# A change to a kernel

A Trainium2 kernel in raw Bass. Each change is traced through the code before it is run; then its result is given, and at the end why.

## The inputs

The reference program's inputs, by name, type and shape:

~~~text
L0_attn_a_x: float32 [2, 1024, 128]
L0_attn_a_w_qkv: float32 [384, 128]
L0_attn_a_w_proj: float32 [128, 128]
L0_attn_a_b_proj: float32 [128]
L0_attn_a_lambda_q1: float32 [4]
L0_attn_a_lambda_k1: float32 [4]
L0_attn_a_lambda_q2: float32 [4]
L0_attn_a_lambda_k2: float32 [4]
L0_attn_a_sub_norm_w: float32 [8]
L0_attn_b_Wq: float32 [128, 128]
L0_attn_b_Wk: float32 [128, 128]
L0_attn_b_Wv: float32 [128, 128]
L0_attn_b_Wo: float32 [128, 128]
L0_attn_b_bo: float32 [128]
L0_ffn_centroids: float32 [64, 128]
L0_ffn_expert_biases: float32 [64]
L0_ffn_Ws_up: float32 [128, 64]
L0_ffn_Ws_down: float32 [64, 128]
L0_ffn_W_up: float32 [64, 128, 64]
L0_ffn_W_down: float32 [64, 64, 128]
~~~

## The kernel

This version passes the check below. Parts that the changes do not touch are left out, as marked.

~~~python
from contextlib import ExitStack
import numpy as np
import concourse.bass as bass
from concourse import mybir
F32 = mybir.dt.float32
F32R = mybir.dt.float32r
BF16 = mybir.dt.bfloat16
ALU = mybir.AluOpType
ACT = mybir.ActivationFunctionType
AX_X = mybir.AxisListType.X
P = 128
BATCH, SEQ, DIM = 2, 1024, 128
NT = BATCH * SEQ // P
TB = SEQ // P
TOK = BATCH * SEQ
BANK = 512
NCH = TOK // BANK
SHIFTS = 4 * BANK // P
# ... lines 19 to 22 left out
R = 4
GPB = SUBS // R
NG = BATCH * GPB
# ... lines 26 to 53 left out
PAIRS = E // 2
FULL = PAIRS // 2
WIDES = FULL + 1
LAG = 4
FPLACES = 4
HPLACES = LAG + 1
ZSLOTS = 3
# ... lines 61 to 71 left out
ITEM = max_pass_items()
def max_slots():
# ... lines 74 to 76 left out
    before = [max((m for m in range(max(0, it - 3), it) if start[m] == start[it]), default=None) for it in range(len(ITEM))]
    return start, before
# ... lines 79 to 81 left out
def score_tiles():
    tiles = {}
    for g in range(-LEAD, NQ + 4):
        for p in range(R):
            if 0 <= g < NQ:
                tiles["score", g, p] = len(tiles)
            if p == 1 and output_at(g) is not None:
                tiles["out", output_at(g)] = len(tiles)
            if p == 1 and shift_at(g) is not None:
                tiles["shift", shift_at(g)] = len(tiles)
    return tiles
TILE = score_tiles()
# ... lines 94 to 104 left out
UP_PARTS = 2 * UP_PIECES
D_ITEM = ring_order([("qk", j, c) for c in range(NCH) for j in range(2)])
SIDE = {
    NQ - 11: [("heads_T", 0)], NQ - 10: [("proj", 0), ("stats", ("f", 0))], NQ - 9: [("norm", ("f", 0))],
    NQ - 7: [("x_T", ("f", 0))], NQ - 6: [("affinity", 0)], NQ - 5: [("top", 0)], NQ - 4: [("sum", 0)], NQ - 2: [("gate_T", 0)],
    (0, 2): [("heads_T", 1)], (0, 4): [("proj", 1), ("stats", ("f", 1))], (0, 6): [("norm", ("f", 1))],
    (0, 8): [("x_T", ("f", 1))], (0, 9): [("affinity", 1)], (0, 10): [("top", 1)], (0, 12): [("sum", 1)],
    (0, 14): [("heads", 1)], (0, 15): [("gate_T", 1)],
# ... lines 113 to 124 stand in the diff
for n, b in ((2, 0), (4, 1)):
    c, f = 2 * b + 1, 2 * b + NCH
    also((n, 5), ("y_T", n - 1), ("stats", ("b", c)))
    also((n, 7), ("norm", ("b", c)))
    also((n, 9), ("x_T", ("b", c)))
    also((n, 10), ("gram", b))
    also((n, 11), ("gram_k", b))
    also((n, 12), ("q_k", b))
    also((n, 13), ("energy", b))
    also((n, 14), ("soft_exp", b), ("soft_mix", b))
    also((n, 15), ("mix_T", b))
    also((n, 16), ("v_mix", b))
    also((n + 1, 0), ("v_all", 2 * b), ("v_all", 2 * b + 1), ("mix_out", b))
# ... lines 138 to 159 stand in the diff
    n, w = divmod(g, WIDES)
    return n * FULL + min(w, FULL)
def is_full(g):
    return g % WIDES < FULL
DVE_SIDE = ("proj", "stats", "norm", "y_T", "out_b", "top", "sum")
POOL_SIDE = ("stats", "x_T", "affinity", "top", "sum", "heads")
POOL_BUSY = 6
def works(where, stages):
    return any(st[0] in stages for st in SIDE.get(where, ()))
def low_on_pool(g):
    here = divmod(g + 1, WIDES)
    if not POOL_BUSY <= g < 2 * NCH * WIDES - 5:
        return False
    if works(here, POOL_SIDE) or works(here, ("norm",)) or works(divmod(g + 2, WIDES), ("norm",)):
        return False
    return (works(here, DVE_SIDE) or here[1] % 3 == 0)
# ... lines 176 to 182 stand in the diff
TAIL_SIDE = [st for st, late in SIDE_ITEMS if not late]
TAIL_ITEMS = sum(not late for _, late in SIDE_ITEMS)
FREED_DVE = ring_order([st for st, late in SIDE_ITEMS if st[0] in BY_DVE or not late])
# ... lines 186 to 192 stand in the diff
        bank.append(4 + n % 3 if n < wide else 3 if n == wide else bank[n - 4])
    bank[TILE["out", 2 * NG - 1]] = DOWN_BANK
    before = [max((m for m in range(max(0, n - 8), n) if bank[m] == bank[n]), default=None) for n in range(len(TILE))]
# ... lines 196 to 205 stand in the diff
                 w_q, w_k, w_v, w_o, b_o, cent, e_bias, ws_up, ws_down, w_up, w_down, out):
    ctx = ExitStack()
    with ctx:
        used = {}
        def sb(name, shape, dt=F32, where=ctx):
            used[where] = used.get(where, 0) + int(np.prod(shape[1:])) * (2 if dt == BF16 else 4)
            return where.enter_context(nc.sbuf_tensor(name, shape, dt))
        def sem(name):
            return ctx.enter_context(nc.semaphore(name))
        X = sb("X", [P, NT, DIM])
        XC = sb("XC", [P, NT, DIM])
        SQ = sb("SQ", [P, NT, DIM])
        XT = sb("XT", [P, TOK])
# ... lines 219 to 223 left out
        WSUL = sb("WSUL", [P, P], F32R); WSDL = sb("WSDL", [P, DIM], F32R)
        WUH = sb("WUH", [P, E * F], F32R); WDH = sb("WDH", [P, PAIRS * DIM], F32R)
        WSUH = sb("WSUH", [P, P], F32R); WSDH = sb("WSDH", [P, DIM], F32R)
        ident = sb("ident", [P, P]); identb = sb("identb", [P, P], BF16)
# ... lines 228 to 242 left out
        O = XT[:].rearrange("p (g t v) -> p g t v", g=NG, t=TB)
# ... lines 244 to 247 left out
        PARTS = sb("PARTS", [P, BATCH, 3, 2, SEQ], BF16, where=prep)
# ... lines 249 to 252 left out
        PR = sb("PR", [P, PRING, R, BANK], where=attn)
# ... lines 254 to 256 left out
        OTS = sb("OTS", [P, 2, BANK], where=attn)
# ... lines 258 to 261 left out
        KA = sb("KA", [P, 2, R // 2, BANK], BF16, where=attn)
        NEGMAX = sb("NEGMAX", [P, 2, SHIFTS], where=attn); SHR = sb("SHR", [P, SHIFTS], where=attn)
# ... lines 264 to 266 left out
        HF = sb("HF", [P, FPLACES, 2, BANK])
        HH = sb("HH", [P, HPLACES, 2, BANK], F32R); HL = sb("HL", [P, HPLACES, 2, BANK], F32R)
        YS = sb("YS", [P, BANK])
# ... lines 270 to 277 left out
        XH = sb("XH", [P, TOK], F32R); XL = sb("XL", [P, TOK], F32R)
        CWT = sb("CWT", [E, BANK]); GATE = sb("GATE", [P, GSLOTS, 2, BANK])
# ... lines 280 to 283 left out
        PS = ctx.enter_context(nc.psum_tensor("PS", [P, 8, BANK], F32))
        q_stack = nc.dram_tensor("q_stack", (NG, R, HD_A, SLOTS, SEQ), BF16, kind="Internal").ap()
        k_stack = nc.dram_tensor("k_stack", (NG, R, HD_A, SLOTS, SEQ), BF16, kind="Internal").ap()
        gate_d = nc.dram_tensor("gate_d", (2 * NCH, E, BANK), F32, kind="Internal").ap()
        mixed_d = nc.dram_tensor("mixed_d", (BATCH, S0, HD_B, HEADS_B, S1), F32, kind="Internal").ap()
# ... lines 289 to 298 left out
        st_w = [sem(f"st_w{b}") for b in range(BATCH)]
# ... lines 300 to 309 left out
        side_full, side_act, side_dve = sem("side_full"), sem("side_act"), sem("side_dve")
# ... lines 311 to 313 left out
        xh_ok, xl_ok = sem("xh_ok"), sem("xl_ok")
# ... lines 315 to 318 left out
        hh_ok, hl_ok, hl_pool, down_ok = sem("hh_ok"), sem("hl_ok"), sem("hl_pool"), sem("down_ok")
        y_evac = sem("y_evac")
        blk_ok, en_in, en_exp, mix_in = (sem(n) for n in ("blk_ok", "en_in", "en_exp", "mix_in"))
        mix_w = [sem(f"mix_w{b}") for b in range(BATCH)]
        mix_r = [sem(f"mix_r{b}") for b in range(BATCH)]
        stored = sem("stored")
        def evacuated(item):
            if item in FREED_DVE:
                return side_dve, FREED_DVE[item] + 1
            return side_act, FREED_ACT[item] + 1
        def part_of(part, j, c):
            return PARTS[:, c // 2, part, j, c % 2 * BANK:(c % 2 + 1) * BANK]
# ... lines 331 to 343 left out
        def _(sp):
            x_rows = x.rearrange("b (n p) c -> p (b n) c", p=P)
            def load_x(c):
                sp.dma_start(X[:, 4 * c:4 * c + 4, :], x_rows[:, 4 * c:4 * c + 4, :]).then_inc(ld_x[c], 16)
# ... lines 348 to 363 left out
            for part, made in enumerate((qk_hi, qk_mid)):
                for j in range(2):
                    sp.wait_ge(made, 2 * NCH // BATCH - 1 + j)
# ... lines 367 to 378 left out
            def load_max(u, g):
                for rp in range(R // 2):
                    if g == 0 and rp:
                        sp.wait_ge(qa_ld[0], MAX_LOADS // 2)
                    for h in range(2):
                        strips = slice(2 * STRIP * h, 2 * STRIP * (h + 1))
                        sp.dma_start(QA[strips, u, rp, :],
                                     q_stack[g, 2 * rp:2 * rp + 2].rearrange("r d c n -> (r d c) n")).then_inc(qa_ld[u], 16)
                        sp.dma_start(KA[strips, u, rp, :],
                                     k_stack[g, 2 * rp:2 * rp + 2, :, :, h * BANK:(h + 1) * BANK].rearrange("r d c n -> (r d c) n")
# ... lines 389 to 391 left out
            def load_up(part):
                es = slice(part * E // UP_PARTS, (part + 1) * E // UP_PARTS)
                sp.dma_start(RAWU[:].rearrange("d (e f) -> d e f", f=F)[:, es, :],
                             w_up[es, :, :].rearrange("e d f -> d e f")).then_inc(ld_up, 16)
            def shift_rows(s, half):
# ... lines 397 to 400 left out
                sp.dma_start(QB[SHIFT_SLOT:P:SLOTS, u, half * BANK:(half + 1) * BANK], SHT[:, half, :]).then_inc(sh_r, 16)
# ... lines 402 to 416 left out
                        sp.wait_ge(st_w[1], STACK_WRITES)
                if more:
                    sp.wait_ge(m_full, ITEM["max", QPG * s + QPG - 1, 1] + 1)
                    load_max(u, s + 2)
                if s < UP_PIECES:
                    for half in range(2):
                        load_up(2 * s + half)
# ... lines 424 to 432 stand in the diff
            write_gates(0)
            for n in range(2 * NCH):
                sp.wait_ge(gate_w, 16 * (n + 1))
                gates = gate_d[n].rearrange("(w u h) t -> w h u t", u=2, h=2)
                for w in range(FULL):
                    k = n * FULL + w
                    if k >= GSLOTS:
                        sp.wait_ge(hf_ok, k - GSLOTS + 1)
                    for h in range(2):
# ... lines 442 to 452 stand in the diff
            def link(ins):
                nsteps[0] += 1
                ins.then_inc(pool_step, 1)
                pool.wait_ge(pool_step, nsteps[0])
            link(nc.gpsimd.memset(ident[:], 0.0))
            nc.gpsimd.affine_select(out=ident[:], in_=ident[:], compare_op=ALU.not_equal, fill=1.0, base=0,
                                    pattern=[[-1, P]], channel_multiplier=1).then_inc(ident_ok, 1)
            pool.wait_ge(ident_ok, 1)
            nc.gpsimd.tensor_copy(identb[:], ident[:]).then_inc(identb_ok, 1)
# ... lines 462 to 467 left out
            def newton(r, t, v, done):
                link(nc.gpsimd.tensor_tensor(t, r, r, op=ALU.mult))
                link(nc.gpsimd.tensor_tensor(t, t, v, op=ALU.mult))
                link(nc.gpsimd.tensor_scalar(t, t, -0.5, 1.5, ALU.mult, ALU.add))
# ... lines 472 to 491 left out
            def split_up(k):
                cols = slice(k * BANK, (k + 1) * BANK)
                pool.wait_ge(ld_up, 16 * UP_PARTS // UP_PIECES * (k + 1))
                link(nc.gpsimd.tensor_tensor(WUH[:, cols], RAWU[:, cols], ZERO[:, 0:1].to_broadcast([P, BANK]), op=ALU.add))
                nc.gpsimd.tensor_tensor(WUL[:, cols], RAWU[:, cols], WUH[:, cols].bitcast(F32), op=ALU.subtract).then_inc(w_lo, 1)
# ... lines 497 to 501 left out
            def shift_parts(hs):
                pool.wait_ge(m_free, ITEM["max", TB * hs + TB - 1, 1] + 1)
                u = hs % 2
                top, rest = (t.rearrange("p (r t) -> p r t", r=R) for t in (NEGMAX[:, u, :], SHR[:]))
                nc.gpsimd.tensor_tensor(SHP[:, u, :, 0, :], top, ZERO[:].rearrange("p (r t) -> p r t", r=R), op=ALU.add).then_inc(sh_split, 1)
                pool.wait_ge(sh_split, (4 * hs + 1))
                nc.gpsimd.tensor_tensor(rest, top, SHP[:, u, :, 0, :], op=ALU.subtract).then_inc(sh_split, 1)
                pool.wait_ge(sh_split, (4 * hs + 2))
                nc.gpsimd.tensor_tensor(SHP[:, u, :, 1, :], rest, ZERO[:].rearrange("p (r t) -> p r t", r=R), op=ALU.add).then_inc(sh_split, 1)
# ... lines 511 to 521 left out
            link(nc.gpsimd.tensor_tensor(lam_p[:, :, 0:2], lam_p[:, :, 0:2], lam_p[:, :, 2:4], op=ALU.add))
            nc.gpsimd.tensor_tensor(lam_s[:], lam_p[:, :, 0], lam_p[:, :, 1], op=ALU.add).then_inc(lam_in, 1)
# ... lines 524 to 527 left out
            for n, (dst, src, hi) in enumerate(((WSUL, RAWSU, WSUH), (WSDL, RAWSD, WSDH))):
# ... lines 529 to 531 left out
            link(nc.gpsimd.tensor_scalar(neg_lam[:], neg_lam[:], -LAMBDA_INIT, None, ALU.add))
            def output(k):
# ... lines 534 to 540 left out
                nc.gpsimd.tensor_scalar(ORT[:], ORT[:], -1.0, 2.0, ALU.mult, ALU.add).then_inc(o_step, 1)
# ... lines 542 to 549 left out
                nc.gpsimd.tensor_tensor(O[:, k // 2, 4 * (k % 2):4 * (k % 2) + 4, :].rearrange("p t (h v) -> p (t h) v", v=VD),
                                        tm[:, :, 0, :], tm[:, :, 1, :], op=ALU.add).then_inc(o_done, 1)
            def heads_norm(k):
# ... lines 553 to 555 left out
                link(nc.gpsimd.tensor_tensor(rms_q[:, :, 0:4], rms_q[:, :, 0:4], rms_q[:, :, 4:8], op=ALU.add))
                link(nc.gpsimd.tensor_tensor(rms_q[:, :, 0:2], rms_q[:, :, 0:2], rms_q[:, :, 2:4], op=ALU.add))
                link(nc.gpsimd.tensor_tensor(rms_v[:], rms_q[:, :, 0], rms_q[:, :, 1], op=ALU.add))
                link(nc.gpsimd.tensor_scalar(rms_v[:], rms_v[:], 1.0 / VD, EPS_A, ALU.mult, ALU.add))
# ... lines 560 to 562 left out
                link(nc.gpsimd.tensor_scalar(rms_t[:], rms_t[:], -0.5, 1.5, ALU.mult, ALU.add))
# ... lines 564 to 572 left out
            for hs in range(1, 2 * NG):
# ... lines 574 to 581 left out
                if hs == 3:
                    pool.wait_ge(ln_xn, NCH)
                    nc.gpsimd.tensor_tensor(X[:], X[:], BPROJ[:].unsqueeze(1).to_broadcast([P, NT, DIM]), op=ALU.add).then_inc(xb_ok, 1)
# ... lines 585 to 588 left out
            def side(where):
                for stage, arg in SIDE.get(where, ()):
                    if stage == "heads":
                        heads(arg)
                    elif stage == "x_T" and arg[0] == "f":
                        cols = slice(chunk_of(arg) * BANK, (chunk_of(arg) + 1) * BANK)
                        pool.wait_ge(xh_ok, arg[1] + 1)
                        nc.gpsimd.tensor_tensor(XL[:, cols], XT[:, cols], XH[:, cols].bitcast(F32), op=ALU.subtract).then_inc(xl_ok, 1)
                    elif stage == "stats":
                        root_of(arg)
                    elif stage == "affinity":
                        pool.wait_ge(*evacuated(("affinity", arg)))
                        nc.gpsimd.tensor_tensor(BI, AFF, EBIAS[:].unsqueeze(1).to_broadcast([P, 4, E]), op=ALU.add).then_inc(bi_ok, 1)
                    elif stage == "top":
# ... lines 603 to 605 left out
                    elif stage == "sum":
                        pool.wait_ge(wrec_ok, arg + 1)
                        if arg:
                            pool.wait_ge(*evacuated(("gate_T", arg - 1)))
                        nc.gpsimd.tensor_tensor(CH, EX, wrec[:].unsqueeze(2).to_broadcast([P, 4, E]), op=ALU.mult).then_inc(ch_ok, 1)
                    elif stage == "x_T":
                        tiles = X[:, 4 * arg[1]:4 * arg[1] + 4, :]
                        pool.wait_ge(ln_xn, LN[arg] + 1)
                        nc.gpsimd.tensor_tensor(tiles, tiles, BO[:].unsqueeze(1).to_broadcast([P, 4, DIM]), op=ALU.add).then_inc(x_biased, 1)
            def low(g):
                pool.wait_ge(hh_ok, g + 1)
                if g >= HPLACES:
                    pool.wait_ge(down_ok, g - HPLACES + 1)
                k, f, u = g % HPLACES, g % FPLACES, 2 if is_full(g) else 1
                nc.gpsimd.tensor_tensor(HL[:, k, 0:u, :], HF[:, f, 0:u, :], HH[:, k, 0:u, :].bitcast(F32),
# ... lines 621 to 629 left out
            for g in range(2 * NCH * WIDES):
                n, w = divmod(g, WIDES)
# ... lines 632 to 636 left out
            if low_on_pool(2 * NCH * WIDES - 1):
                low(2 * NCH * WIDES - 1)
        @block.scalar
        def _(act):
            def evac(key, dst, src):
                n = A_ITEM[key]
                act.wait_ge(a_full, n + 1)
                nc.scalar.activation(dst, src(a_bank(n)), ACT.Copy).then_inc(a_free, 1)
            def transposed(c):
                evac(("xT", c), XT[:, c * BANK:(c + 1) * BANK], lambda n: PS[:, n, :])
# ... lines 647 to 650 left out
            def high_part(j, c):
                n = D_ITEM["qk", j, c]
                act.wait_ge(d_full, n + 1)
                nc.scalar.activation(part_of(0, j, c), PS[:, 4 + n % 4, :], ACT.Copy).then_inc(qk_hi, 1)
            def middle_part(j, c):
                n = D_ITEM["qk", j, c]
                act.wait_ge(qk_r1, n + 1)
                nc.scalar.activation(part_of(1, j, c), R1[:, n % 4, :], ACT.Copy).then_inc(qk_mid, 1)
# ... lines 659 to 661 left out
            def centroids():
                n = A_ITEM["centT"]
                act.wait_ge(a_full, n + 1)
                nc.scalar.activation(CT[:], PS[:, a_bank(n), 0:E], ACT.Copy)
                nc.scalar.activation(WVT[:], PS[:, a_bank(n), E:E + DIM], ACT.Copy).then_inc(a_free, 1)
# ... lines 667 to 692 left out
            nc.scalar.activation(WDH[:], RAWD[:], ACT.Copy).then_inc(w_hi, 1)
# ... lines 694 to 707 left out
            for dst, src in ((WSUH, RAWSU), (WSDH, RAWSD)):
                nc.scalar.activation(dst[:], src[:], ACT.Copy).then_inc(w_hi, 1)
            act.wait_ge(first_ld, FIRST_LOADS)
            act.wait_ge(st_w[0], STACK_WRITES)
            def exp_quad(s):
# ... lines 713 to 716 left out
                for p, r in enumerate(SCORE_ORDER):
# ... lines 718 to 722 left out
                    if p == 1 and output_at(s) is not None and output_at(s) < DVE_OUT:
                        copy_out(output_at(s))
            def evac_out(k):
# ... lines 726 to 728 left out
                nc.scalar.activation(OTS[:, k % 2, :], PS[:, 7, :], ACT.Copy).then_inc(o_evac, 1)
            def copy_out(k):
# ... lines 731 to 734 left out
                nc.scalar.activation(OSB[:, k % 2, :, :], PS[:, SCORE_BANK[n], :].rearrange("p (m v) -> p m v", v=STRIP)[:, :, 0:VD + 1],
                                     ACT.Copy).then_inc(out_ok, 1)
            def side_evac(item, dst, src, func=ACT.Copy):
                act.wait_ge(side_full, SIDE_ITEM[item] + 1)
                nc.scalar.activation(dst, src, func).then_inc(side_act, 1)
            def side(where, routing=False, mid=False):
                for item in SIDE.get(where, ()) if routing else side_work(where, mid):
                    stage, arg = item
                    bank = side_bank(item) if item in SIDE_ITEM else None
                    if routing and (stage != "affinity" or item in TAIL_SIDE):
                        continue
                    if item in TAIL_SIDE:
                        if stage == "affinity":
                            act.wait_ge(*evacuated(item))
                            nc.scalar.activation(EX, AFF, ACT.Exp, scale=-1.0).then_inc(ex_ok, 1)
                    elif stage == "heads_T":
                        side_evac(item, XT[:, arg * BANK:(arg + 1) * BANK], PS[:, bank, :])
                    elif stage == "x_T":
                        cols = slice(chunk_of(arg) * BANK, (chunk_of(arg) + 1) * BANK)
# ... lines 754 to 766 stand in the diff
                            continue
                        act.wait_ge(*evacuated(item))
                        act.wait_ge(ch_ok, arg)
                        nc.scalar.activation(EX, AFF, ACT.Sigmoid).then_inc(ex_ok, 1)
                    elif stage == "gate_T":
                        act.wait_ge(gate_w, 16 * arg)
                        side_evac(item, CWT[:], PS[0:E, bank, :])
# ... lines 774 to 776 left out
                    elif stage == "mix_T":
                        side_evac(item, MIX[:], PS[:, bank, 0:DIM])
                    elif stage == "v_all":
# ... lines 780 to 782 left out
                        side_evac(item, VP[:, :, h * (S1 // 2):(h + 1) * (S1 // 2)],
                                  PS[:, bank, :].rearrange("p (j i) -> p i j", i=S0))
                    elif stage == "mix_out":
                        act.wait_ge(*evacuated(("v_all", 2 * arg + 1)))
                        act.dma_start(mixed_d[arg].rearrange("i d a j -> (d a) i j"), VP[:]).then_inc(mix_w[arg], 16)
                    elif stage == "mix_back":
                        act.wait_ge(mix_w[arg], 16)
                        if arg:
                            act.wait_ge(*evacuated(("out_b", 1)))
                        act.dma_start(RT[:], mixed_d[arg].rearrange("i d a j -> (i d) (a j)")).then_inc(mix_r[arg], 16)
            def high(g):
                if g >= HPLACES:
                    act.wait_ge(down_ok, g - HPLACES + 1)
# ... lines 796 to 799 left out
                k, f, u = g % HPLACES, g % FPLACES, 2 if is_full(g) else 1
                nc.scalar.activation(HH[:, k, 0:u, :], HF[:, f, 0:u, :], ACT.Copy).then_inc(hh_ok, 1)
            def silu(g):
                act.wait_ge(z_full, g + 1)
                z = 2 * (g % ZSLOTS)
                if is_full(g):
                    nc.scalar.activation(PS[:, z:z + 2, :], PS[:, z:z + 2, :], ACT.Silu).then_inc(silu_ok, 1)
                    return
                if g >= FPLACES:
                    act.wait_ge(hh_ok, g - FPLACES + 1)
# ... lines 810 to 818 stand in the diff
            silu(0)
            silu(1)
            for g in range(2 * NCH * WIDES):
                n, w = divmod(g, WIDES)
                side((n, w))
                if g > 1:
                    silu(g)
                if n and w == LAG - 1:
                    chunk_sum(n - 1)
                side((n, w), mid=True)
                if g:
# ... lines 830 to 836 stand in the diff
            nsteps = [0]
            def link(ins):
                nsteps[0] += 1
                ins.then_inc(dve_step, 1)
                dve.wait_ge(dve_step, nsteps[0])
            def stats(key):
                n, c = LN[key], chunk_of(key)
                for t in range(4):
                    last = nc.vector.bn_stats(ln_st[:, n % 2, t, :], X[:, 4 * c + t, :])
# ... lines 846 to 849 left out
                nc.vector.tensor_scalar(ln_ve[:, n % 2, :], ln_mv[:, n % 2, :, 1], LN_EPS, None, ALU.add).then_inc(ln_var, 1)
            def norm(key):
                n, c = LN[key], chunk_of(key)
                dve.wait_ge(ln_r_ok, n + 1)
                for t in range(4):
                    last = nc.vector.tensor_scalar(XC[:, 4 * c + t, :], X[:, 4 * c + t, :], ln_mv[:, n % 2, t, 0:1],
# ... lines 856 to 874 left out
            for c in range(NCH):
                dve.wait_ge(ld_x[c], 16)
                stats(("a", c))
                if 1 <= c <= 2:
                    norm(("a", c - 1))
            rest(0, 0)
            norm(("a", 2))
# ... lines 882 to 886 left out
            norm(("a", 3))
            dve.wait_ge(ident_ok, 1)
            link(nc.vector.tensor_reduce(T8[:], ident[:].rearrange("p (a d) -> p d a", d=HD_B), axis=AX_X, op=ALU.add))
            link(nc.vector.tensor_reduce(H16[:], ident[:].rearrange("p (a d) -> p a d", d=HD_B), axis=AX_X, op=ALU.add))
# ... lines 891 to 895 left out
            def max_quad(s):
                for key in quad_items(s):
                    if key[2] == 0 and shift_at(s) is not None:
# ... lines 899 to 910 left out
                if not quad_items(s) and shift_at(s) is not None:
# ... lines 912 to 930 left out
            def gated(g):
# ... lines 932 to 934 left out
                if g >= FPLACES:
                    dve.wait_ge(hh_ok, g - FPLACES + 1)
                    dve.wait_ge(hl_ok, lows_before(g - FPLACES + 1, False))
                    dve.wait_ge(hl_pool, lows_before(g - FPLACES + 1, True))
                nc.vector.tensor_tensor(HF[:, k, :, :], PS[:, z:z + 2, :], GATE[:, h % GSLOTS, :, :], op=ALU.mult).then_inc(hf_ok, 1)
            def low(g):
                if g >= HPLACES:
                    dve.wait_ge(down_ok, g - HPLACES + 1)
                dve.wait_ge(hh_ok, g + 1)
                k, f, u = g % HPLACES, g % FPLACES, 2 if is_full(g) else 1
                nc.vector.tensor_tensor(HL[:, k, 0:u, :], HF[:, f, 0:u, :], HH[:, k, 0:u, :].bitcast(F32),
                                        op=ALU.subtract).then_inc(hl_ok, 1)
            def side(where):
                for item in SIDE.get(where, ()):
                    stage, arg = item
                    bank = side_bank(item) if item in SIDE_ITEM else None
                    if item in FREED_DVE:
                        dve.wait_ge(side_full, SIDE_ITEM[item] + 1)
                    if item in TAIL_SIDE and stage == "heads_T":
                        nc.vector.tensor_copy(XT[:, arg * BANK:(arg + 1) * BANK], PS[:, bank, :]).then_inc(side_dve, 1)
                    elif item in TAIL_SIDE and stage == "x_T":
                        cols = slice(chunk_of(arg) * BANK, (chunk_of(arg) + 1) * BANK)
                        nc.vector.tensor_copy(XT[:, cols], PS[:, bank, :])
                        nc.vector.tensor_copy(XH[:, cols], PS[:, bank, :]).then_inc(xh_ok, 1)
                        dve.wait_ge(xh_ok, arg[1] + 1)
                        dve.sem_inc(side_dve, 1)
                    elif item in TAIL_SIDE and stage == "affinity":
                        nc.vector.tensor_copy(AFF, PS[:, bank, 0:4 * E].rearrange("p (t e) -> p t e", e=E)).then_inc(side_dve, 1)
                    elif item in TAIL_SIDE and stage == "gate_T":
                        nc.vector.tensor_copy(CWT[:], PS[0:E, bank, :]).then_inc(side_dve, 1)
                    elif stage in ("proj", "out_b"):
                        tiles = X[:, 4 * arg:4 * arg + 4, :].rearrange("p t c -> p (t c)")
                        if stage == "proj":
                            dve.wait_ge(xb_ok, 1)
# ... lines 969 to 977 stand in the diff
                        dve.wait_ge(*evacuated(before))
                        stats(arg)
                    elif stage == "norm":
                        norm(arg)
                    elif stage == "top":
                        if isinstance(where, int):
                            dve.wait_ge(ex_ok, arg + 1)
                            link(nc.vector.tensor_scalar(EX, EX, 1.0, None, ALU.add))
# ... lines 986 to 994 left out
                    elif stage == "sum":
                        dve.wait_ge(picked, arg + 1)
                        link(nc.vector.tensor_reduce(wsum[:], EX, axis=AX_X, op=ALU.add))
                        link(nc.vector.tensor_scalar(wsum[:], wsum[:], 1e-8, None, ALU.add))
                        nc.vector.reciprocal(wrec[:], wsum[:]).then_inc(wrec_ok, 1)
                    elif stage == "gram":
                        nc.vector.tensor_copy(GRAM[:], PS[:, bank, 0:DIM]).then_inc(side_dve, 1)
                    elif stage == "gram_k":
                        nc.vector.tensor_copy(GK[:], PS[:, bank, 0:DIM]).then_inc(side_dve, 1)
                    elif stage == "q_k":
# ... lines 1005 to 1007 left out
                        nc.vector.tensor_reduce(QKR[:], QK[:].rearrange(by_head, d=HD_B), axis=AX_X, op=ALU.add).then_inc(side_dve, 1)
                    elif stage == "energy":
                        link(nc.vector.tensor_reduce(en_m[:], PS[:, bank, 0:HEADS_B], axis=AX_X, op=ALU.max))
                        nc.vector.tensor_scalar(EN[:], PS[:, bank, 0:HEADS_B], en_m[:], None, ALU.subtract).then_inc(side_dve, 1)
                        dve.wait_ge(*evacuated(item))
                        dve.sem_inc(en_in, 1)
                    elif stage == "soft_mix":
                        dve.wait_ge(en_exp, arg + 1)
                        link(nc.vector.tensor_reduce(en_s[:], EN[:], axis=AX_X, op=ALU.add))
# ... lines 1017 to 1021 left out
                    elif stage == "v_mix":
                        nc.vector.tensor_copy(VMIX[:].rearrange("p (d a) -> p a d", a=HEADS_B),
                                              PS[:, bank, 0:DIM].rearrange("p (a d) -> p a d", d=HD_B)).then_inc(side_dve, 1)
# ... lines 1025 to 1033 left out
            for g in range(2 * NCH * WIDES):
                n, w = divmod(g, WIDES)
# ... lines 1036 to 1040 left out
            if not low_on_pool(2 * NCH * WIDES - 1):
                low(2 * NCH * WIDES - 1)
            side((2 * NCH, 0))
        @block.tensor
        def _(pe):
            mm = nc.tensor.matmul
            def ring(key, items, full, free, put):
# ... lines 1048 to 1050 left out
                put(a_bank(n) if items is A_ITEM else 4 + n % 4).then_inc(full, 1)
            def transposes(tiles):
                def put(n):
                    for j, t in enumerate(tiles):
                        last = nc.tensor.transpose(PS[:, n, j * P:j * P + t.shape[0]], t, ident[0:t.shape[0], 0:t.shape[0]])
                    return last
                return put
            def warm(times):
                for _ in range(times):
                    mm(PS[:, 7, :], identb[:], ONES[:, 0:BANK], start=True, stop=True)
# ... lines 1061 to 1066 left out
            def chunk(w, c):
                return lambda n: mm(PS[:, n, :], w, XT[:, c * BANK:(c + 1) * BANK], start=True, stop=True)
# ... lines 1069 to 1082 left out
            def values(c):
# ... lines 1084 to 1088 left out
                tokens(XT, WT[:, 2, :], c)(a_bank(n)).then_inc(a_full, 1)
            def centroids():
# ... lines 1091 to 1093 left out
                nc.tensor.transpose(PS[:, a_bank(n), 0:E], CENT[:], ident[0:E, 0:E])
                nc.tensor.transpose(PS[:, a_bank(n), E:E + DIM], WB[:, 2, :], ident[:]).then_inc(a_full, 1)
# ... lines 1096 to 1117 left out
            def m_items(which):
                for key in which:
                    it = ITEM[key]
                    e = MAX_SLOT[it]
                    if MAX_BEFORE[it] is not None:
# ... lines 1123 to 1127 left out
                    if hs == 0:
                        strip = slice(STRIP * r, STRIP * (r + 1))
                        for h in range(2):
                            last = mm(PS[:, e + h, :], QB[strip, 0, nt * P:(nt + 1) * P],
                                      KB[strip, 0, h * BANK:(h + 1) * BANK], start=True, stop=True)
# ... lines 1133 to 1152 left out
            def bank_free(n):
                before = TILE_BEFORE[n]
                if before is not None:
                    kind, *at = TILE_NAME[before]
# ... lines 1157 to 1164 left out
            def scores(s, p):
# ... lines 1166 to 1175 left out
                strip = slice(STRIP * r, STRIP * (r + 1))
                mm(PS[:, SCORE_BANK[n], :], KB[strip, u, mt * P:(mt + 1) * P],
                   QB[strip, u, half * BANK:(half + 1) * BANK], start=True, stop=True).then_inc(s_full, 1)
            def out_tile(k):
# ... lines 1180 to 1182 left out
                for j in range(4):
                    last = nc.tensor.transpose(PS[:, SCORE_BANK[n], j * P:(j + 1) * P], OTS[:, k % 2, j * P:(j + 1) * P], ident[:])
                last.then_inc(s_full, 1)
            def weighted_values(s, h):
# ... lines 1187 to 1196 left out
                cols = slice(h * BANK // 2, (h + 1) * BANK // 2) if mt else slice(0, BANK)
                for r in range(R):
                    last = mm(PS[STRIP * r:STRIP * (r + 1), 7, cols], VG[:, u, mt, r // 2, :], PR[:, s % PRING, r, cols],
# ... lines 1200 to 1202 left out
            def quad(s):
# ... lines 1204 to 1210 left out
                if output_at(s) is not None:
                    out_tile(output_at(s))
                if shift_at(s) is not None:
# ... lines 1214 to 1221 left out
                if s >= NQ - BODY + HEAD_Q:
                    side(s)
                if valued:
                    weighted_values(s - 1, 1)
            def side(where, mid=False):
                for item in side_work(where, mid):
                    stage, arg = item
                    bank = side_bank(item) if item in SIDE_ITEM else None
# ... lines 1230 to 1236 stand in the diff
                    if stage == "heads_T":
                        pe.wait_ge(heads_ok, arg // 2 + 1)
                        last = transposes([XC[:, 4 * arg + j, :] for j in range(4)])(bank)
                    elif stage == "proj":
                        pe.wait_ge(*evacuated(("heads_T", arg)))
                        last = tokens(XT, WT[:, 3, :], arg)(bank)
                    elif stage == "x_T":
                        c = chunk_of(arg)
                        pe.wait_ge(ln_xn, LN[arg] + 1)
                        last = transposes([XC[:, 4 * c + j, :] for j in range(4)])(bank)
                    elif stage == "affinity":
                        pe.wait_ge(*evacuated(("x_T", ("f", arg))))
                        for j in range(4):
                            t = 4 * (arg % NCH) + j
                            last = mm(PS[:, bank, j * E:(j + 1) * E], XT[:, t * P:(t + 1) * P], CT[:], start=True, stop=True)
                    elif stage == "gate_T":
# ... lines 1253 to 1261 stand in the diff
                            last = mm(PS[:, bank, 0:DIM], t, t, start=j == 0, stop=j == TB - 1)
                    elif stage == "gram_k":
                        pe.wait_ge(*evacuated(("gram", arg)))
                        last = mm(PS[:, bank, 0:DIM], GRAM[:], WB[:, 1, :], start=True, stop=True)
                    elif stage == "q_k":
                        pe.wait_ge(*evacuated(("gram_k", arg)))
                        last = mm(PS[:, bank, 0:DIM], WB[:, 0, :], GK[:], start=True, stop=True)
                    elif stage == "energy":
                        pe.wait_ge(blk_ok, 1)
                        pe.wait_ge(*evacuated(("q_k", arg)))
                        last = mm(PS[:, bank, 0:HEADS_B], BLK[:], QKR[:], start=True, stop=True)
                    elif stage == "mix_T":
                        pe.wait_ge(mix_in, arg + 1)
                        last = nc.tensor.transpose(PS[:, bank, 0:DIM], MIXT[:], ident[:])
                    elif stage == "v_mix":
                        pe.wait_ge(*evacuated(("mix_T", arg)))
                        last = mm(PS[:, bank, 0:DIM], WVT[:], MIX[:], start=True, stop=True)
                    elif stage == "v_all":
                        pe.wait_ge(*evacuated(("v_mix", arg // 2)))
                        pe.wait_ge(*evacuated(("x_T", ("b", arg))))
                        last = chunk(VMIX[:], arg)(bank)
                    elif stage == "out_b":
                        pe.wait_ge(mix_r[arg // 2], 16)
                        last = tokens(RT, WB[:, 3, :], arg % 2)(bank)
                    last.then_inc(side_full, 1)
            def split3(dst, ah, al, bh, bl, first, last):
                mm(dst, ah, bh, start=first, stop=False)
                mm(dst, ah, bl, start=False, stop=False)
                return mm(dst, al, bh, start=False, stop=last)
            def up(g):
                n, w = divmod(g, WIDES)
                cols = slice(n % NCH * BANK, (n % NCH + 1) * BANK)
                if g >= ZSLOTS:
                    before = g - ZSLOTS
                    if is_full(before):
                        pe.wait_ge(hf_ok, full_before(before) + 1)
                    else:
                        pe.wait_ge(silu_ok, before + 1)
                for u in range(2 if w < FULL else 1):
                    j = 2 * w + u
                    wh, wl = (WUH[:, j * P:(j + 1) * P], WUL[:, j * P:(j + 1) * P]) if w < FULL else (WSUH[:], WSUL[:])
                    last = split3(PS[:, 2 * (g % ZSLOTS) + u, :], wh, wl, XH[:, cols], XL[:, cols], True, True)
                last.then_inc(z_full, 1)
            def down(g):
                n, w = divmod(g, WIDES)
                k = g % HPLACES
                if w == 0 and n:
                    pe.wait_ge(y_evac, n)
                pe.wait_ge(hh_ok, g + 1)
                if low_on_pool(g):
                    pe.wait_ge(hl_pool, lows_before(g + 1, True))
                else:
                    pe.wait_ge(hl_ok, lows_before(g + 1, False))
                for u in range(2 if w < FULL else 1):
                    j = 2 * w + u
                    wh, wl = (WDH[:, j * DIM:(j + 1) * DIM], WDL[:, j * DIM:(j + 1) * DIM]) if w < FULL else (WSDH[:], WSDL[:])
                    last = split3(PS[:, DOWN_BANK, :], wh, wl, HH[:, k, u, :], HL[:, k, u, :], j == 0, w == FULL)
                last.then_inc(down_ok, 1)
# ... lines 1320 to 1325 left out
            pe.wait_ge(*evacuated(("gate_T", 0)))
# ... lines 1327 to 1331 left out
            for g in range(2 * NCH * WIDES):
                n, w = divmod(g, WIDES)
                if g == LAG:
                    pe.wait_ge(out_ok, 2 * NG)
                side((n, w))
                if w == 0 and n:
                    pe.wait_ge(xl_ok, n + 1)
                if g > 1:
                    up(g)
                side((n, w), mid=True)
                if g >= LAG:
                    down(g - LAG)
            for g in range(2 * NCH * WIDES - LAG, 2 * NCH * WIDES):
                down(g)
            side((2 * NCH, 0))
_INS = ["L0_attn_a_x", "L0_attn_a_w_qkv", "L0_attn_a_w_proj", "L0_attn_a_b_proj", "L0_attn_a_lambda_q1",
        "L0_attn_a_lambda_k1", "L0_attn_a_lambda_q2", "L0_attn_a_lambda_k2", "L0_attn_a_sub_norm_w",
        "L0_attn_b_Wq", "L0_attn_b_Wk", "L0_attn_b_Wv", "L0_attn_b_Wo", "L0_attn_b_bo", "L0_ffn_centroids",
        "L0_ffn_expert_biases", "L0_ffn_Ws_up", "L0_ffn_Ws_down", "L0_ffn_W_up", "L0_ffn_W_down"]
_OUTS = [((BATCH, SEQ, DIM), "float32")]
def kernel(**inputs):
    import numpy as _np
    import concourse.bacc as _bacc
    from concourse import mybir as _mybir
# ... lines 1356 to 1368 left out
~~~

## The check

Each version is built for the chip and then run in the instruction-level simulator with its race detector on. The run must end, and the outputs must be finite and agree with the reference within bounds. A version can fail by a data race, a semaphore race, a deadlock, NaN or inf, wrong values, a read of memory that it has not written, or a refusal by the build. The simulator fills memory that was never written with NaN and refuses most reads of bytes that still belong to an earlier tile.

## Change 1, to the kernel above

~~~diff
--- before.py
+++ after.py
@@ -113,12 +113,12 @@
     (1, 2): [("heads_T", 2)], (1, 4): [("proj", 2), ("stats", ("f", 2))], (1, 5): [("y_T", 0), ("stats", ("b", 0))],
     (1, 6): [("norm", ("f", 2))], (1, 7): [("norm", ("b", 0))], (1, 8): [("x_T", ("f", 2))], (1, 9): [("affinity", 2)],
     (1, 10): [("top", 2), ("heads_T", 3)], (1, 11): [("x_T", ("b", 0))], (1, 12): [("sum", 2), ("proj", 3), ("stats", ("f", 3))],
-    (1, 14): [("norm", ("f", 3))], (1, 15): [("gate_T", 2)], (1, 16): [("x_T", ("f", 3))],
-    (2, 0): [("affinity", 3)], (2, 1): [("top", 3)], (2, 3): [("sum", 3)], (2, 7): [("gate_T", 3)],
+    (1, 14): [("norm", ("f", 3))], (1, 15): [("gate_T", 2)],
+    (2, 0): [("x_T", ("f", 3))], (2, 1): [("affinity", 3)], (2, 2): [("top", 3)], (2, 4): [("sum", 3)], (2, 8): [("gate_T", 3)],
     (4, 0): [("affinity", 5)], (4, 1): [("top", 5)], (4, 3): [("sum", 5)], (4, 7): [("gate_T", 5)],
     (6, 0): [("affinity", 7)], (6, 1): [("top", 7)], (6, 3): [("sum", 7)], (6, 6): [("gate_T", 7)], (6, 7): [("y_T", 5)],
     (7, 5): [("y_T", 6)],
-    (8, 0): [("y_T", 7)],
+    (8, 0): [("y_T", 7), ("y_T_end", 7)],
 }
 def also(where, *items):
     SIDE[where] = SIDE.get(where, []) + list(items)
@@ -138,22 +138,21 @@
     also((n + 1, 2), ("mix_back", b))
     also((n + 1, 5), ("out_b", 2 * b), ("stats", ("f", f)))
     also((n + 1, 6), ("out_b", 2 * b + 1), ("stats", ("f", f + 1)))
-    also((n + 1, 7), ("y_T", n), ("norm", ("f", f)))
+    also((n + 1, 7), ("norm", ("f", f)), ("y_T", n))
     also((n + 1, 8), ("norm", ("f", f + 1)))
     also((n + 1, 9), ("x_T", ("f", f)))
     if b == 0:
         also((n + 1, 9), ("stats", ("b", 2)))
     also((n + 1, 10), ("affinity", f))
     also((n + 1, 11), ("top", f), ("x_T", ("f", f + 1)))
-    if b == 0:
-        also((n + 1, 11), ("norm", ("b", 2)))
     also((n + 1, 12), ("sum", f))
     if b == 0:
+        also((n + 2, 4), ("norm", ("b", 2)))
         also((n + 2, 8), ("x_T", ("b", 2)))
-    also((n + 1, 15), ("gate_T", f))
+    also((n + 1, 15 if b else 14), ("gate_T", f))
 MID_PAIR = ([("x_T", ("f", 1)), ("affinity", 1)]
             + [(stage, b) for stage in ("mix_T", "v_mix", "mix_out", "mix_back") for b in range(BATCH)]
-            + [("v_all", 2 * b + 1) for b in range(BATCH)])
+            + [("v_all", 2 * b + 1) for b in range(BATCH)] + [("y_T", 2), ("y_T", 4)])
 def side_work(where, mid=False):
     return [item for item in SIDE.get(where, ()) if (item in MID_PAIR) == mid]
 def full_before(g):
@@ -176,7 +175,7 @@
 def lows_before(g, pool):
     return sum(low_on_pool(k) == pool for k in range(g))
 SIDE_STEPS = sorted([k for k in SIDE if isinstance(k, int)]) + sorted([k for k in SIDE if not isinstance(k, int)])
-BY_DVE = ("proj", "y_T", "out_b", "gram", "gram_k", "q_k", "energy", "v_mix")
+BY_DVE = ("proj", "y_T", "y_T_end", "out_b", "gram", "gram_k", "q_k", "energy", "v_mix")
 BY_ACT = ("heads_T", "x_T", "affinity", "gate_T", "mix_T", "v_all")
 SIDE_ITEMS = [(st, not isinstance(k, int)) for k in SIDE_STEPS for st in SIDE[k] if st[0] in BY_DVE + BY_ACT]
 SIDE_ITEM = ring_order([st for st, _ in SIDE_ITEMS])
@@ -186,7 +185,7 @@
 FREED_ACT = ring_order([st for st, late in SIDE_ITEMS if st[0] in BY_ACT and late])
 SIDE_ORDER = [st for st, _ in SIDE_ITEMS]
 LN = ring_order([("a", c) for c in range(NCH)] + [st[1] for k in SIDE_STEPS for st in SIDE[k] if st[0] == "stats"])
-TAIL_BANK, DOWN_BANK, SIDE_BANK = 1, 6, 7
+TAIL_BANK, DOWN_BANK, SIDE_BANK, END_BANK = 1, 6, 7, 2
 def score_banks():
     wide, bank = TILE["score", NQ - LEAD + 1, 0], []
     for n in range(len(TILE)):
@@ -196,10 +195,16 @@
     return bank, before
 SCORE_BANK, TILE_BEFORE = score_banks()
 def side_bank(item):
+    if item[0] == "y_T_end":
+        return END_BANK
     return TAIL_BANK if SIDE_ITEM[item] < TAIL_ITEMS else SIDE_BANK
 def bank_before(item):
     n = SIDE_ITEM[item]
     return SIDE_ORDER[n - 1] if n else None
+def y_tiles(item):
+    if item[1] < 2 * NCH - 1:
+        return 0, 4
+    return (0, 2) if item[0] == "y_T" else (2, 4)
 def chunk_of(key):
     return key[1] % NCH
 def hybrid_layer(nc, x, w_qkv, w_proj, b_proj, lam_q1, lam_k1, lam_q2, lam_k2, sub_w,
@@ -424,9 +429,10 @@
             for s in range(NG):
                 group_loads(s, s < NG - 2)
             rows_out = out.rearrange("b (n p) c -> p (b n) c", p=P)
-            def store(c):
-                sp.wait_ge(*evacuated(("y_T", NCH + c)))
-                sp.dma_start(rows_out[:, 4 * c:4 * c + 4, :], X[:, 4 * c:4 * c + 4, :]).then_inc(stored, 16)
+            def store(stage, c, first, end):
+                sp.wait_ge(*evacuated((stage, NCH + c)))
+                tiles = slice(4 * c + first, 4 * c + end)
+                sp.dma_start(rows_out[:, tiles, :], X[:, tiles, :]).then_inc(stored, 16)
             def write_gates(n):
                 sp.wait_ge(*evacuated(("gate_T", n)))
                 sp.dma_start(gate_d[n], CWT[:]).then_inc(gate_w, 16)
@@ -442,11 +448,12 @@
                         sp.dma_start(GATE[E * h:E * (h + 1), k % GSLOTS, :, :],
                                      gates[w, h].partition_broadcast(E)).then_inc(gate_ld[k % GSLOTS], 16)
                     if n > NCH and w == 9:
-                        store(n - NCH - 1)
+                        store("y_T", n - NCH - 1, 0, 4)
                 if n < 2 * NCH - 1:
                     write_gates(n + 1)
-            store(NCH - 1)
-            sp.wait_ge(stored, 16 * NCH)
+            store("y_T", NCH - 1, 0, 2)
+            store("y_T_end", NCH - 1, 2, 4)
+            sp.wait_ge(stored, 16 * (NCH + 1))
         @block.gpsimd
         def _(pool):
             nsteps = [0]
@@ -754,13 +761,10 @@
                         act.wait_ge(side_full, SIDE_ITEM[item] + 1)
                         if arg[0] == "b" or arg[1] >= NCH:
                             act.wait_ge(xl_ok, arg[1] % NCH + 1)
-                        if arg[0] == "b":
-                            nc.scalar.activation(XT[:, cols], PS[:, bank, :], ACT.Copy).then_inc(side_act, 1)
-                        else:
-                            nc.scalar.activation(XT[:, cols], PS[:, bank, :], ACT.Copy)
-                            nc.scalar.activation(XH[:, cols], PS[:, bank, :], ACT.Copy).then_inc(xh_ok, 1)
-                            act.wait_ge(xh_ok, arg[1] + 1)
-                            act.sem_inc(side_act, 1)
+                        nc.scalar.activation(XT[:, cols], PS[:, bank, :], ACT.Copy).then_inc(side_act, 1)
+                        if arg[0] == "f":
+                            act.wait_ge(*evacuated(item))
+                            nc.scalar.activation(XH[:, cols], XT[:, cols], ACT.Copy).then_inc(xh_ok, 1)
                     elif stage == "affinity":
                         if not routing:
                             side_evac(item, AFF, PS[:, bank, 0:4 * E].rearrange("p (t e) -> p t e", e=E))
@@ -810,9 +814,9 @@
                     act.wait_ge(hl_ok, lows_before(g - FPLACES + 1, False))
                     act.wait_ge(hl_pool, lows_before(g - FPLACES + 1, True))
                 nc.scalar.activation(HF[:, g % FPLACES, 0, :], PS[:, z, :], ACT.Silu).then_inc(silu_ok, 1)
-            def chunk_sum(n):
+            def chunk_sum(n, first=0, end=BANK):
                 act.wait_ge(down_ok, (n + 1) * WIDES)
-                nc.scalar.activation(YS[:], PS[:, DOWN_BANK, :], ACT.Copy).then_inc(y_evac, 1)
+                nc.scalar.activation(YS[:, first:end], PS[:, DOWN_BANK, first:end], ACT.Copy).then_inc(y_evac, 1)
             for s in range(NQ):
                 exp_quad(s)
                 side(s)
@@ -830,7 +834,8 @@
                     high(g - 1)
                 side((n, w), True)
             high(2 * NCH * WIDES - 1)
-            chunk_sum(2 * NCH - 1)
+            chunk_sum(2 * NCH - 1, 0, BANK // 2)
+            chunk_sum(2 * NCH - 1, BANK // 2, BANK)
             side((2 * NCH, 0))
         @block.vector
         def _(dve):
@@ -969,9 +974,10 @@
                         else:
                             dve.wait_ge(x_biased, arg + 1)
                         nc.vector.tensor_tensor(tiles, tiles, PS[:, bank, :], op=ALU.add).then_inc(side_dve, 1)
-                    elif stage == "y_T":
-                        tiles = X[:, 4 * (arg % NCH):4 * (arg % NCH) + 4, :].rearrange("p t c -> p (t c)")
-                        nc.vector.tensor_tensor(tiles, tiles, PS[:, bank, :], op=ALU.add).then_inc(side_dve, 1)
+                    elif stage in ("y_T", "y_T_end"):
+                        first, end = y_tiles(item)
+                        tiles = X[:, 4 * (arg % NCH) + first:4 * (arg % NCH) + end, :].rearrange("p t c -> p (t c)")
+                        nc.vector.tensor_tensor(tiles, tiles, PS[:, bank, first * P:end * P], op=ALU.add).then_inc(side_dve, 1)
                     elif stage == "stats":
                         c = chunk_of(arg)
                         before = {"f": ("proj", c) if arg[1] < NCH else ("out_b", c), "b": ("y_T", c)}[arg[0]]
@@ -1230,7 +1236,9 @@
                     if item not in SIDE_ITEM:
                         continue
                     before = bank_before(item)
-                    if before is not None:
+                    if stage == "y_T_end":
+                        pe.wait_ge(hh_ok, 2 * NCH * WIDES)
+                    elif before is not None:
                         pe.wait_ge(*evacuated(before))
                     elif SIDE_ITEM[item] == 0:
                         pe.wait_ge(m_free, ITEM["max", NQ - 1, 1] + 1)
@@ -1253,9 +1261,10 @@
                         pe.wait_ge(ch_ok, arg + 1)
                         for j in range(4):
                             last = nc.tensor.transpose(PS[0:E, bank, j * P:(j + 1) * P], CH[:, j, :], ident[:])
-                    elif stage == "y_T":
-                        pe.wait_ge(y_evac, arg + 1)
-                        last = transposes([YS[:, j * P:(j + 1) * P] for j in range(4)])(bank)
+                    elif stage in ("y_T", "y_T_end"):
+                        pe.wait_ge(y_evac, arg + 1 + (stage == "y_T_end"))
+                        for j in range(*y_tiles(item)):
+                            last = nc.tensor.transpose(PS[:, bank, j * P:(j + 1) * P], YS[:, j * P:(j + 1) * P], ident[:])
                     elif stage == "gram":
                         for j in range(TB):
                             t = XC[:, arg * TB + j, :]
~~~

### Trace

1. Hunks in order.
   - SIDE: x_T f3 moves to (2,0), then affinity, top, sum and gate_T 3 to (2,1), (2,2), (2,4), (2,8). (8,0) gains y_T_end 7.
   - `also`: y_T n follows norm at (n+1,7), norm b2 moves to (4,4), gate_T 4 to (3,14). MID_PAIR gains y_T 2 and y_T 4.
   - BY_DVE gains y_T_end. END_BANK = 2, with `side_bank` and `y_tiles` adapted.
   - SP: `store` takes a stage and a tile range; final wait on `stored`.
   - ACT: x_T raises side_act after XT and makes XH from XT. `chunk_sum` is split for the last chunk.
   - DVE: y_T by tile range.
   - PE: y_T_end waits on hh_ok instead of the previous bank owner; transposes by `y_tiles`.

2. Sizes. Side positions reach w = 16 and WIDES = FULL + 1. The E line is left out; with FULL = 16, WIDES = 17 and g runs 0..135. Chunk 7 starts at g = 119, so g = 133 is w = 14, 134 is w = 15, and 135 is w = 16 (shared expert).

3. Does bank 2 still hold z data when y_T_end writes it? Slots are 2*(g%3): g = 133 uses banks 2 and 3, 134 uses 4 and 5, 135 uses 0. The last owner is g = 133, with readers silu(133) on ACT and gated(133) on DVE. PE waits `hh_ok, 2 * NCH * WIDES` = 136, which ACT raises only with high(135), after silu(133). For DVE, part of high's wait is left out, but PE also ran down(133). It waits `hl_ok, lows_before(134, False)`, since low_on_pool is false from g = 131. That count needs DVE's low(133), which reads the HF slot that gated(133) filled; every value of hl_ok comes from DVE in order. Gated(133) is finished, and bank 2 is free.

4. Can two engines meet in a bank at the end? PE writes bank 7 (y_T 7) while ACT reads bank 6 in the second `chunk_sum`. PE then writes bank 2 while DVE reads bank 7. DVE reads bank 2 only after side_full reaches y_T_end's number. Bank 6 has no PE write after down(135), and `chunk_sum` waits down_ok 136. The Trainium skill's PSUM page makes same bank and quadrant the collision condition; no pair shares one.

5. y_evac values. Chunks 0..6 bring it to 7, the first half to 8, the second to 9. y_T 7 waits 8 and reads YS 0:256; y_T_end waits 7+1+1 = 9 and reads 256:512. ACT writes 256:512 while PE reads 0:256, which is disjoint. Old YS reads by y_T 6 at (7,5) precede down(135) on PE, and the skill's tensor page says matmuls complete in program order, so down_ok 136 covers them. down's wait tops out at 7. No starvation.

6. Index check for the end. y_T 7: tiles 0,2, X tiles 12..13, PS columns 0:256. y_T_end: X tiles 14..15, PS bank 2 columns 256:512. PE writes exactly j = 2,3 there. Both are complete in the columns that DVE reads. Earlier y_T items get 0,4 as before. Stores: 3 whole + 2 halves = 5 = NCH+1, and the wait is 16*5. Each store waits its own FREED_DVE number; DVE takes y_T then y_T_end, the list order, so counts match.

7. PE skips `evacuated(before)` for y_T_end. Does any count slip? side_full is raised by PE alone in order, and y_T 7's data is in another bank. No.

8. ACT x_T. XT is written with side_act +1. ACT waits for its own number, then reads XT, so the same-engine read is held. Bank 7 is freed after the only PSUM read. Did anyone take side_act as "XH ready"? PE's up reads XH behind `xl_ok, n + 1`, and Pool's XL waits xh_ok arg+1. Affinity needs only XT. The next overwrite of XT in that chunk is x_T b, with `act.wait_ge(xl_ok, ...)`, which follows the XH copy. Concurrent XT reads by PE and ACT are harmless. The f32r value is the same copy of the same fp32 number.

9. Do xh_ok increments from DVE (f0) and ACT (f1) race? ACT's f1 first waits side_full, and PE reached that item through waits that include the tail x_T's side_dve, given after DVE's wait on xh_ok. The order persists although ACT's own later wait is gone. Pool consumes xh_ok as a monotone count; ACT increments it in f order.

10. Chunk 3 routing. x_T f3 at (2,0) follows norm f3 at (1,14). XH/XL chunk 3 are needed at n = 3 behind xl_ok 4. gate_T 3 at (2,8) precedes SP's write_gates(3), issued after chunk 2's loads. PE at (2,0) needs xl_ok 3, from f2 at (1,8). The f3 item does not block it.

11. LN slots with norm b2 late. Order of stats: f4 (3,5), f5 (3,6), b2 (3,9), b3 (4,5); norms: f4 (3,7), f5 (3,8), b2 (4,4), b3 (4,7). Same order, so ln_xn counts hold. Slot parity: b2 reuses f4's slot after norm f4; b3 reuses f5's after norm f5. The next user of b2's slot is f6 at (5,5). X chunk 2 is untouched between (3,9) and (4,4): y_T 2 was earlier, and Pool's BO add at (4,8) waits for ln_xn. x_T b2 at (4,8) finds XC ready.

12. y_T 2 and 4 in the mid slot. At (3,7) PE runs up(g) first, which needs gated(g-3), issued on DVE before its side at g. DVE's norm f4 needs Pool's root from (3,5). Neither waits on y_T. y_evac 3 comes from `chunk_sum(2)` at (3,3). Norm f4 reads X chunk 0 while y_T 2 writes chunk 2; at (5,7) the chunks are 2 and 0. Stats b2 at (3,9) still follows y_T 2. No cycle forms, and step (3,7) has only one ring item, so item order is kept.

13. gate_T 4 at (3,14). Sum 4 is at (3,12); PE waits ch_ok 5. ACT waits gate_w 64, the four writes 0..3, whose last was issued after chunk 2's loads. SP is then in chunk 3, where its loads wait on hf_ok counts of past groups. Fine. low_on_pool is recomputed from SIDE for all engines alike, so lows_before stays consistent; the loop bodies of DVE and Pool around `low` are left out.

14. Weighing. The riskiest new access is PE's write of bank 2 for y_T_end. It is closed by `pe.wait_ge(hh_ok, 2 * NCH * WIDES)` together with down(133)'s hl_ok wait. The XH copy is closed by `act.wait_ge(*evacuated(item))`. No fault was found; the remaining doubt lies in left-out lines of `norm`, `root_of` and the loops. The forecast is a pass.

Verdict before the run: it passes the check (chance of passing: 86 in 100).

### Result

The version passed the check.

## Why change 1 passed

A near version failed with a data race:

~~~text
PsumBankConflict: PSUM bank conflict (core 0): Activation READ(PS) and the earlier PE WRITE(PS) both use PSUM bank 6, partitions 0-31, and nothing orders them: the earlier instruction is PE instruction #5989 and engine Activation is only synchronized with PE instructions through #5986.
Prior Instruction I-17560 :  PE Matmult out=[dt.float32@PS_set+3328:[[4096, 128], [1, 256]]] in=[dt.float32r@HH_set+256:[[5120, 128], [1, 256]], dt.float32r@WSDL_set:[[128, 128], [1, 128]]] start_tensor_calc=False stop_tensor_calc=True tile_size=(128, 128) tile_position=(0, 0)  update:S[down_ok]++1
[cut]
~~~

From that version to this one (the hunks that bear on the fault; 3 others are left out):

~~~diff
--- before.py
+++ after.py
@@ -814,5 +816,5 @@
                 nc.scalar.activation(HF[:, g % FPLACES, 0, :], PS[:, z, :], ACT.Silu).then_inc(silu_ok, 1)
             def chunk_sum(n, first=0, end=BANK):
-                act.wait_ge(down_ok, (n + 1) * WIDES + (first > 0))
+                act.wait_ge(down_ok, (n + 1) * WIDES)
                 nc.scalar.activation(YS[:, first:end], PS[:, DOWN_BANK, first:end], ACT.Copy).then_inc(y_evac, 1)
             for s in range(NQ):
@@ -1292,11 +1294,4 @@
                         last = tokens(RT, WB[:, 3, :], arg % 2)(bank)
                     last.then_inc(side_full, 1)
-            def down_end():
-                w, k = FULL, (2 * NCH * WIDES - 1) % HPLACES
-                pe.wait_ge(hh_ok, 2 * NCH * WIDES)
-                pe.wait_ge(hl_ok, lows_before(2 * NCH * WIDES, False))
-                for h in range(2):
-                    cols = slice(h * BANK // 2, (h + 1) * BANK // 2)
-                    split3(PS[:, DOWN_BANK, cols], WSDH[:], WSDL[:], HH[:, k, 0, cols], HL[:, k, 0, cols], False, h == 1).then_inc(down_ok, 1)
             def split3(dst, ah, al, bh, bl, first, last):
                 mm(dst, ah, bh, start=first, stop=False)
@@ -1356,7 +1351,6 @@
                 if g >= LAG:
                     down(g - LAG)
-            for g in range(2 * NCH * WIDES - LAG, 2 * NCH * WIDES - 1):
+            for g in range(2 * NCH * WIDES - LAG, 2 * NCH * WIDES):
                 down(g)
-            down_end()
             side((2 * NCH, 0))
 _INS = ["L0_attn_a_x", "L0_attn_a_w_qkv", "L0_attn_a_w_proj", "L0_attn_a_b_proj", "L0_attn_a_lambda_q1",
~~~

The delicate place is DOWN_BANK, bank 6. The change splits the last `chunk_sum` into two ACT copies of columns 0:256 and 256:512, so an early start of the first copy would meet PE still writing the bank.

Here the last `down` issues all its matmuls over the full width and raises `down_ok` once. Both copies wait `act.wait_ge(down_ok, (n + 1) * WIDES)`, and nothing on PE writes bank 6 afterwards.

The near version replaced that last `down` with `down_end`, which raised `down_ok` after each column half. Its first copy waited for the first of the two increments only, while the second copy's wait had `+ (first > 0)`. The message fits. The prior write is at `PS_set+3328`, which is 6*512 + 256, the second half of bank 6. It carries the `down_ok` update and is PE #5989, while Activation was synchronized through #5986. The three matmuls of the second `split3` lie between. The reader is likely the first copy, since the printed part does not show its columns.

The deciding rule is in the message and in the Trainium skill's PSUM page: two engines may not use one bank and quadrant unordered, even at disjoint columns.

The trace in hindsight. The forecast was right. Step 4 decided it: "Bank 6 has no PE write after down(135), and `chunk_sum` waits down_ok 136." That is the property the near version lost. Recounted: 133 % 3 = 1 gives banks 2 and 3; `y_evac` reaches 9; stores are 3 + 2 = 5; the Pool limit is 136 - 5 = 131. Step 2 took FULL = 16 without the E line. Steps 12 and 13 relied on loop bodies of DVE and Pool that are left out. The pass settles the doubts about `norm`, `root_of` and those loops for the simulator only; a chip was not run.

To carry over. When a PSUM copy-out is split by columns, check that the first part waits for the last matmul into the whole bank, because disjoint columns of one bank and quadrant still conflict between engines.
